# A change to a kernel

A Trainium2 kernel in raw Bass. Each change is traced through the code before it is run; then its result is given, and at the end why.

## The inputs

From the reference program:

~~~python
kernel_name = 'mk_perceiver_d2_seqx_r8_e969d4'
~~~

The reference program's inputs, by name, type and shape:

~~~text
x: float32 [16, 64, 256]
ctx_512: float32 [16, 128, 64]
L0_xattn_Wq: float32 [2048, 256]
L0_xattn_w_kc_q: float32 [16, 128, 192]
L0_xattn_w_kc_kv: float32 [16, 128, 64]
L0_xattn_W_qr: float32 [16, 192, 64]
L0_xattn_W_kr: float32 [16, 64, 64]
L0_xattn_Wo: float32 [256, 2048]
L0_attn_Wq: float32 [256, 256]
L0_attn_Wk: float32 [256, 256]
L0_attn_Wv: float32 [256, 256]
L0_attn_Wo: float32 [256, 256]
L0_ffn_SU_ug: float32 [256]
L0_ffn_SU_dp: float32 [1024]
L0_ffn_Wscale_ug: float32 [2048]
L0_ffn_Wscale_dp: float32 [256]
L0_ffn_W_up: float32 [1024, 256]
L0_ffn_W_gate: float32 [1024, 256]
L0_ffn_W_down: float32 [256, 1024]
L1_xattn_Wq: float32 [256, 256]
L1_xattn_Wkv_expand: float32 [512, 64]
L1_xattn_Wout: float32 [256, 256]
L1_attn_W_qkv: float32 [8192, 256]
L1_attn_W_z: float32 [4096, 256]
L1_attn_W_a: float32 [32, 256]
L1_attn_W_b: float32 [32, 256]
L1_attn_conv_w: float32 [8192, 4]
L1_attn_A_log: float32 [32]
L1_attn_dt_bias: float32 [32]
L1_attn_norm_w: float32 [128]
L1_attn_W_out: float32 [256, 4096]
L1_ffn_gate_w: float32 [32, 256]
L1_ffn_Wg: float32 [32, 96, 256]
L1_ffn_Wu: float32 [32, 96, 256]
L1_ffn_Wd: float32 [32, 256, 96]
~~~

## The kernel

This version passes the check below. Parts that the changes do not touch are left out, as marked.

~~~python
import numpy as np
import concourse.bass as bass
from concourse import mybir
from contextlib import ExitStack
F32 = mybir.dt.float32
ALU = mybir.AluOpType
ACT = mybir.ActivationFunctionType
AX = mybir.AxisListType
P = 128
B, S, D = 16, 64, 256
TILES = B * S // P
DC = D // P
# ... lines 13 to 19 left out
HK, HV, DK = 16, 32, 128
# ... lines 21 to 37 left out
        return np.repeat(np.sin(f), 2, axis=-1), np.repeat(np.cos(f), 2, axis=-1)
# ... lines 39 to 69 left out
def build(nc, d, out):
    root = ExitStack()
    with root:
# ... lines 73 to 98 left out
        acc, th = flow[:, 0, :, :], flow[:, 1, :, :]
        PS = root.enter_context(nc.psum_tensor("PS", [P, 8, 512], F32))
# ... lines 101 to 123 left out
def phase1(nc, d, sb, semaphores, C, over, X, HT, PS, con, carrier, bn, mv, ve, rstd, hn, kvr, kvT, ctT, TTd, W2, weights, early, b1, q):
# ... lines 125 to 127 left out
    with ExitStack() as ctx:
# ... lines 129 to 148 left out
        def qbank(f, t):
            return 2 + 3 * f + t
        def view(ap):
            return ap.rearrange("p (b s) -> p b s", s=S)
        with nc.Block() as block:
# ... lines 154 to 364 left out
            def _(v):
# ... lines 366 to 417 left out
                def butterfly(k):
                    flat = dn[:, :, :].rearrange("p c n -> p (c n)")
                    src, dst = ((flat, b1[:, 0, :]), (b1[:, 0, :], b1[:, 1, :]), (b1[:, 1, :], flat))[k]
                    a0 = src.rearrange("p (g two n) -> p g two n", two=2, n=D << k)
# ... lines 422 to 446 left out
def phase2(nc, d, sb, semaphores, C, over, each, X, HT, PS, carrier, bn, mv, ve, rstd, hn, kvr, kvT, ctT, TTd, W2, weights, early, yA, acc, th, b1, q):
# ... lines 448 to 450 left out
    with ExitStack() as ctx:
# ... lines 452 to 487 left out
        wk, wv, wz, wc, wo, nw, wab, al, dtb = early
        with nc.Block() as block:
# ... lines 490 to 501 left out
            def _(pe):
# ... lines 503 to 555 left out
                def project(t, a):
                    p, n = at(t)
                    wq = aw[:, :, 0:D] if a == 0 else xw[:, :, 0:D]
                    pe.wait_ge(s[f"hT{p}"], n * 4 + 2 * a + 1)
                    for c in range(DC):
                        for k in range(DC):
                            mm = pe.matmul(PS[:, 2 * p, c * P:(c + 1) * P], wq[:, k, c * P:(c + 1) * P], hT[:, p, k, :],
                                           start=(k == 0), stop=(k == DC - 1))
                    for c in range(DC):
                        if a == 0:
                            for k in range(DC):
                                mm = pe.matmul(PS[:, 2 * p, D + c * P:D + (c + 1) * P], aw[:, k, D + c * P:D + (c + 1) * P], hT[:, p, k, :],
                                               start=(k == 0), stop=(k == DC - 1))
                        else:
                            mm = pe.matmul(PS[:, 2 * p, D + c * P:D + (c + 1) * P], xkv[:, c * P:(c + 1) * P],
                                           ctT[:, t, :, :], start=True, stop=True)
                    mm.then_inc(s[f"qk{p}"], 1)
                    if a == 0:
                        for k in range(DC):
                            mm = pe.matmul(PS[:, 2 * p + 1, 0:D], hT[:, p, k, :], aw[:, k, 2 * D:3 * D], start=(k == 0), stop=(k == DC - 1))
                    else:
                        mm = pe.matmul(PS[:, 2 * p + 1, 0:D], ctT[:, t, :, :].rearrange("p b s -> p (b s)"), xkv[:, D:2 * D], start=True, stop=True)
                    mm.then_inc(s[f"vm{p}"], 1)
                def scores(t, a):
                    p, n = at(t)
                    pe.wait_ge(s[f"kb{p}"], n * 2 + a + 1)
                    pe.wait_ge(s[f"vv{p}"], (n * 2 + a) * 4 + 4)
                    for c in range(DC):
                        for b in range(2):
                            for r in range(2):
                                rows = slice(64 * r, 64 * r + 64)
                                mm = pe.matmul(PS[64 * b:64 * b + S, 2 * p + r, c * 256:(c + 1) * 256], qT[rows, p, c, b * S:(b + 1) * S],
                                               keys(p)[rows, 2 * c + b, :, :].rearrange("p h s -> p (h s)"), start=True, stop=True)
                    mm.then_inc(s[f"sc{p}"], 1)
# ... lines 590 to 605 left out
                def project_out(t, a):
                    p, n = at(t)
                    wo = aw[:, :, 3 * D:4 * D] if a == 0 else xw[:, :, D:2 * D]
# ... lines 609 to 686 left out
            def _(a):
# ... lines 688 to 752 left out
                def tanh(t, b):
                    p, n = at(t)
                    a.wait_ge(s[f"ug{p}"], n * 2 + b + 1)
                    a.activation(b2[:, p, b * 512:(b + 1) * 512], bank(p, 1), ACT.Tanh, scale=0.5).then_inc(s[f"th{p}"], 1)
# ... lines 757 to 810 left out
            def _(v):
# ... lines 812 to 869 left out
                def w_conv(k):
                    for i in range(3):
                        a0 = acc[:, k % 2, :].rearrange("p (b s) -> p b s", s=S)[:, :, i + 1:S]
                        p0 = PS[:, k % 2, :].rearrange("p (b s) -> p b s", s=S)[:, :, 0:S - 1 - i]
# ... lines 874 to 916 left out
def phase3(nc, d, sb, semaphores, C, over, each, X, HT, PS, carrier, early, yA, acc, th, bn, mv, ve, rstd, hn, wg0):
    TK = B * S
    with ExitStack() as ctx:
        ga = sb(ctx, "ga", [P, TILES, 2 * HV])
        wk, wv, wz, wc, wo, nw, wab, al, dtb = early
# ... lines 922 to 939 left out
        so = sb(ctx, "so", [P, 2, TK])
        ogT = sb(ctx, "ogT", [P, 2, TK])
        z2 = sb(ctx, "z2", [P, TILES, 2, DK])
# ... lines 943 to 953 left out
        T = sb(ctx, "T", [P, 2, TILES, S])
# ... lines 955 to 957 left out
        Ms = sb(ctx, "Ms", [P, 2, TILES, S])
        V = sb(ctx, "V", [P, 2, TILES, DK])
# ... lines 960 to 972 stand in the diff
        def qbank(h, q):
            return PLACE[q] % 2 if h == 0 else QB[q]
        def flows(h, q):
            return PLACE[q] % 2 if h == 0 else q % 2
# ... lines 977 to 979 left out
        def wide(b0):
            return PS[:, b0:b0 + 2, :].rearrange("p k n -> p (k n)")
        def bank(k):
            return PS[:, k, :].rearrange("p (n s) -> p n s", s=S)
        def pairs(c):
            return wide(2).rearrange("p (n c t) -> p n c t", c=2, t=S)[:, :, c, :]
        def obank(hv):
            return 4 if hv == 0 else 6
        def zbank(j, m):
            if j == 0:
                return (5, 7, 5, 5)[m]
            return ZB[m] if j < LAST else (1, 0, 1, 0)[m]
# ... lines 992 to 1001 left out
        with nc.Block() as block:
            @block.sync
            def _(sp):
# ... lines 1005 to 1012 left out
                def load_out(h):
                    o = KW + VW + ZW
                    sp.dma_start(wo[:, :, :].rearrange("p c n -> p (c n)"), head(h)[:, o:o + 2 * D]).then_inc(s["oin"], 16)
                def load_taps(h):
                    sp.dma_start(wc[:, h % 2, :], head(h)[:, KW + VW + ZW + 2 * D:]).then_inc(s["cin"], 16)
# ... lines 1018 to 1052 left out
                def step(j):
# ... lines 1054 to 1068 left out
                    if j > 0:
                        sp.wait_ge(s["wo"], j * 2)
# ... lines 1071 to 1076 left out
                sp.sem_inc(s["conv"], 3 * AHEAD)
# ... lines 1078 to 1083 left out
                sp.dma_start(wg0[:, :, :, :, :], d["moe_gu"][:, 0:PIECE, :, :, :]).then_inc(s["gin"], 16)
                for j in range(HK):
                    step(j)
                sp.wait_ge(s["gin"], 16)
            @block.tensor
            def _(pe):
                def project(h, q):
                    c, f = q // 2, q % 2
                    if q == 0:
                        pe.wait_ge(s["win"], h * 16 + 16)
                    if q == 4:
                        pe.wait_ge(s["vin"], h * 16 + 16)
                    if h == 0:
                        pe.wait_ge(s["conv"], 3 * PLACE[q] - 3)
                    elif q == 7:
                        pe.wait_ge(s["conv"], h * 24 + 21)
                    elif q >= 2:
                        pe.wait_ge(s["conv"], h * 24 + q * 3 - 3)
                    elif h == 1:
                        pe.wait_ge(s["conv"], (21, 24)[q])
# ... lines 1104 to 1110 stand in the diff
                        mm = pe.matmul(PS[:, qbank(h, q), :], w[:, o:o + DK], HT[:, k, f * 512:(f + 1) * 512],
                                       start=(k == 0), stop=(k == DC - 1))
                    mm.then_inc(s["pj"], 1)
                def project_z(j, m):
                    if m == 0:
                        pe.wait_ge(s["zin"], j * 16 + 16)
                    if j == 0 and m == 0:
                        pe.wait_ge(s["ab_v"], 2)
                    elif j == 0 and m == 1:
                        pe.wait_ge(s["e"], 2)
                    elif j == 0:
# ... lines 1122 to 1129 stand in the diff
                        n = 2 * m + w
                        for k in range(DC):
                            mm = pe.matmul(PS[:, zbank(j, m), w * 256:(w + 1) * 256], HT[:, k, n * P:(n + 1) * P],
                                           wz[:, k * 2 * DK:(k + 1) * 2 * DK], start=(k == 0), stop=(k == DC - 1))
                    mm.then_inc(s["zz"], 1)
                def place(hv, b):
                    return 64 * b if hv == 0 else 64 * (1 - b)
                def decay_sums(h):
                    for hv in range(2):
                        pe.wait_ge(s["gm"], h * 2 + hv + 1)
                        if hv == 0 and h == 1:
                            pe.wait_ge(s["e"], 2)
                            pe.wait_ge(s["z2"], 2)
                        elif hv == 0 and h == 2:
                            pe.wait_ge(s["gz"], 1)
                        elif hv == 0 and h > 2:
                            pe.wait_ge(s["xa"], h * 2 - 4)
                        if h == 0:
                            pe.matmul(PS[:, 6 + hv, :], C("after"), flat(gm[:, hv, :, :]), start=True, stop=True).then_inc(s["dps"], 1)
                    if h > 0:
                        for c in range(4):
                            for b in range(2):
                                for hv in range(2):
                                    r, w = slice(64 * b, 64 * b + S), slice(place(hv, b), place(hv, b) + S)
# ... lines 1154 to 1160 stand in the diff
                    if h > 1:
                        pe.wait_ge(s["ogs"], h * 2 - 3)
                    for n in range(TILES):
                        for b in range(2):
                            o = n * P + b * S
# ... lines 1166 to 1171 stand in the diff
                        pe.wait_ge(s["ogs"], h * 2 - 2)
                    for n in range(TILES):
                        for b in range(2):
                            o = n * P + b * S
                            mm = pe.matmul(PS[64 * b:64 * b + S, 2 + n // 4, (n % 4) * P:(n % 4 + 1) * P], y(0, 1, o, S)[:, 0, :],
                                           y(0, 2, o, S), start=True, stop=True)
                    mm.then_inc(s["kk"], 1)
                def turn_v(h, hv):
                    pe.wait_ge(s["y"], h * NQ + 6 + 2 * hv)
                    if hv == 1:
                        pe.wait_ge(s["vc"], h * 2 + 1)
                    elif h < 2:
                        pe.wait_ge(s["av"], h * 2 + 2)
                        pe.wait_ge(s["pd"], h * 2 + 2)
                    else:
                        pe.wait_ge(s["xa"], h * 2 - 3)
                    for n in range(TILES):
                        mm = pe.transpose(PS[:, 2 + n // 4, (n % 4) * P:(n % 4 + 1) * P], y(2 + hv, 3 + hv, n * P, P)[:, 0, :], C("ident"))
                    mm.then_inc(s["vt"], 1)
                def cross(j):
                    pe.wait_ge(s["t16"], j * 64 + 64)
                    if j + 1 < HK:
                        pe.wait_ge(s["e"], j * 2 + 4)
                    else:
                        pe.wait_ge(s["xa"], j * 2 - 2)
# ... lines 1197 to 1203 left out
                def grow(j):
                    pe.wait_ge(s["xs"], j * 3 + 2)
# ... lines 1206 to 1212 left out
                    mm.then_inc(s["yy"], 1)
                def lower_cross(j):
                    pe.wait_ge(s["tu"], j + 1)
                    pe.wait_ge(s["todd"], j * 64 + 64)
                    for n in range(TILES):
                        for b in range(2):
                            for hv in range(2):
                                r, w = slice(64 * b, 64 * b + S), place(hv, b)
                                mm = pe.matmul(PS[w:w + S, 6 + hv, n * 2 * SUB:(n + 1) * 2 * SUB], AT[r, j % 2, hv, n, :], T[r, hv, n, 0:2 * SUB],
# ... lines 1222 to 1227 stand in the diff
                    if j + 1 < HK:
                        pe.wait_ge(s["dg"], j * 2 + 3)
                    else:
                        pe.wait_ge(s["ogs"], j * 2)
                    for n in range(TILES):
                        for b in range(2):
                            for hv in range(2):
                                r, w = slice(64 * b, 64 * b + S), place(hv, b)
                                mm = pe.matmul(PS[w:w + S, 4 + hv, n * S:(n + 1) * S], T[r, hv, n, :], PT[r, j % 2, hv, n, :],
                                               start=(n == 0), stop=(n == TILES - 1))
                    mm.then_inc(s["mt"], 2)
                def correct(j):
                    pe.wait_ge(s["xs"], j * 3 + 3)
                    pe.wait_ge(s["zs"], j + 1)
# ... lines 1242 to 1247 left out
                    mm.then_inc(s["ct"], 1)
                def outs(j):
                    pe.wait_ge(s["mss"], j * 2 + 2)
                    pe.wait_ge(s["vc"], j * 2 + 2)
# ... lines 1252 to 1260 left out
                def turn_out(g, hv):
                    pe.wait_ge(s[f"og{hv}"], g + 1)
                    if hv == 1:
                        if g < LAST:
                            pe.wait_ge(s["vc"], g * 2 + 4)
                        else:
                            pe.wait_ge(s["xa"], g * 2 - 1)
# ... lines 1268 to 1270 left out
                    mm.then_inc(s["ogt"], 1)
                def project_out(g, m):
                    if m == 0:
                        pe.wait_ge(s["ogs"], g * 2 + 2)
                        pe.wait_ge(s["wof"], g + 1)
# ... lines 1276 to 1278 left out
                    if m == 2 and g < LAST:
                        pe.wait_ge(s["gz"], g * 2 + 3)
                    if m == 2 and g == LAST:
                        pe.wait_ge(s["xa"], g * 2)
                    for w in range(2):
                        n = 2 * m + w
                        for hv in range(2):
                            mm = pe.matmul(PS[:, wbank(m), w * D:(w + 1) * D], ogT[:, hv, n * P:(n + 1) * P], wo[:, hv, :],
                                           start=(hv == 0), stop=(hv == 1))
                    if m % 2:
                        mm.then_inc(s["wo"], 1)
                def step(j):
                    h, g = j + 1, j - 1
                    project(h, 0)
                    project(h, 1)
                    turn_v(j, 1)
                    decay_sums(h)
                    project(h, 2)
                    project(h, 3)
                    turn_out(g, 0)
# ... lines 1299 to 1315 stand in the diff
                        project_out(g, m)
                    turn_v(h, 0)
# ... lines 1318 to 1323 left out
                project_ab()
                project(0, 1)
# ... lines 1326 to 1332 stand in the diff
                project_z(0, 1)
                turn_v(0, 0)
                def first():
                    project(1, 0)
                    turn_v(0, 1)
                    project(1, 1)
                    project_z(0, 2)
                    decay_sums(1)
                    project(1, 2)
                    project_z(0, 3)
# ... lines 1343 to 1349 stand in the diff
                    mix(0)
                    project(1, 6)
                    correct(0)
                    project(1, 7)
                    outs(0)
                    turn_v(1, 0)
                def last():
                    j, g = LAST, LAST - 1
                    turn_v(j, 1)
                    project_z(j, 0)
                    turn_out(g, 0)
                    project_z(j, 1)
                    turn_out(g, 1)
                    cross(j)
                    project_z(j, 2)
# ... lines 1365 to 1383 left out
            def _(a):
                def tap(h, q):
                    c, f = q // 2, q % 2
                    if q == 0:
                        a.wait_ge(s["cin"], h * 16 + 16)
                    a.wait_ge(s["pj"], nth(h, q) + 1)
                    a.wait_ge(s["y"], nth(h, q) - 1)
                    a.activation(acc[:, flows(h, q), :], PS[:, qbank(h, q), :], ACT.Copy, scale=wc[:, h % 2, 4 * c + 3:4 * c + 4]).then_inc(s["tap"], 1)
                def tanh(h, q):
                    a.wait_ge(s["conv"], nth(h, q) * 3 + 3)
                    a.activation(th[:, flows(h, q), :], acc[:, flows(h, q), :], ACT.Tanh, scale=0.5).then_inc(s["th"], 1)
                def tanh_z(j, m):
                    a.wait_ge(s["zz"], j * 4 + m + 1)
                    if j * 4 + m >= 2:
                        a.wait_ge(s["z2"], j * 4 + m - 1)
                    a.activation(thz[:, m % 2, :], PS[:, zbank(j, m), :], ACT.Tanh, scale=0.5).then_inc(s["zt"], 1)
# ... lines 1400 to 1405 left out
                def keep_X(j):
                    a.wait_ge(s["x"], j * 2 + 1)
                    for c in range(2):
                        a.activation(Xs[:, :, c * SUB:(c + 1) * SUB].rearrange("p (h n) s -> p h n s", h=2),
                                     PS[:, 6:8, 0:256].rearrange("p h (n c s) -> p h n c s", c=2, s=SUB)[:, :, :, c, :], ACT.Copy,
                                     scale=C("rows")[:, c:c + 1]).then_inc(s["xs"], 1)
                def keep_lower(j):
                    a.wait_ge(s["x"], j * 2 + 2)
                    a.activation(flat2(Xs[:, :, :]).rearrange("p (h n) -> p h n", h=2), PS[:, 6:8, 0:256], ACT.Copy, scale=C("rows")[:, 2:3]).then_inc(s["xs"], 1)
                def keep_Z(j):
                    a.wait_ge(s["mt"], j * 2 + 2)
                    a.activation(matrices(Zs[:, :, :, :]), wide(4).rearrange("p (m s) -> p m s", s=S)[:, :, 2 * SUB:S],
                                 ACT.Copy).then_inc(s["zs"], 1)
# ... lines 1419 to 1426 stand in the diff
                        a.wait_ge(s["o"], h * 2 - 2 + hv + 1)
                    if hv == 0:
                        a.activation(flat(V[:, 0, :, :]), wide(2), ACT.Copy).then_inc(s["vc"], 1)
                    else:
                        a.activation(flat(V[64:P, 1, :, :]), wide(2)[0:64, :], ACT.Copy)
                        a.activation(flat(V[0:64, 1, :, :]), wide(2)[64:P, :], ACT.Copy).then_inc(s["vc"], 1)
                def swap_scale(h):
                    a.wait_ge(s["rr"], h * 3 + 3)
                    if h > 1:
                        a.wait_ge(s["mss"], h * 2 - 2)
                    a.activation(skx[64:P, h % 2, :], sk[0:64, h % 2, :], ACT.Copy)
                    a.activation(skx[0:64, h % 2, :], sk[64:P, h % 2, :], ACT.Copy).then_inc(s["sx"], 1)
                def scale_wo(g):
                    a.wait_ge(s["oin"], g * 16 + 16)
                    a.activation(wo[:, :, :], wo[:, :, :], ACT.Copy, scale=nw[:, :]).then_inc(s["wof"], 1)
                def keep_out(g, hv):
                    a.wait_ge(s["ogt"], g * 2 + hv + 1)
                    if g > 0:
                        a.wait_ge(s["wo"], g * 2)
                    a.activation(ogT[:, hv, :], wide(4 if hv == 0 else 2), ACT.Copy).then_inc(s["ogs"], 1)
                def step(j):
                    h, g = j + 1, j - 1
                    tap(h, 0)
                    tap(h, 1)
# ... lines 1451 to 1482 stand in the diff
                a.activation(al[:, :], al[:, :], ACT.Exp).then_inc(s["ab_a"], 1)
                tap(0, 1)
# ... lines 1485 to 1489 left out
                tap(0, 3)
                tanh(0, 1)
                tanh(0, 3)
                tap(0, 5)
                tanh(0, 5)
# ... lines 1495 to 1498 left out
                tap(0, 6)
                tanh(0, 6)
# ... lines 1501 to 1503 left out
                a.activation(gs[0:64, :, :], other[64:P], ACT.Copy).then_inc(s["gsw"], 1)
# ... lines 1505 to 1510 left out
                def first():
# ... lines 1512 to 1514 left out
                    tanh(1, 0)
                    tanh_z(0, 2)
                    decays(1)
                    tap(1, 2)
                    tanh(1, 1)
                    tanh_z(0, 3)
                    tap(1, 3)
                    tanh(1, 2)
                    tap(1, 4)
                    tanh(1, 3)
                    keep_X(0)
                    tanh(1, 4)
                    tap(1, 5)
                    tanh(1, 5)
                    keep_lower(0)
                    keep_Z(0)
                    tap(1, 6)
                    tanh(1, 6)
# ... lines 1533 to 1539 stand in the diff
                    j, g = LAST, LAST - 1
                    keep_v(j, 1)
                    tanh_z(j, 0)
                    keep_out(g, 0)
                    tanh_z(j, 1)
                    keep_out(g, 1)
                    scale_wo(g)
                    keep_X(j)
                    tanh_z(j, 2)
# ... lines 1549 to 1555 stand in the diff
                    step(j)
                last()
                scale_wo(LAST)
                keep_out(LAST, 0)
            @block.gpsimd
            def _(g):
                g.memset(T[:, :, :, :], 0.0).then_inc(s["zero"], 1)
                g.memset(TT16[:, :, :, :], 0.0).then_inc(s["zero"], 1)
# ... lines 1564 to 1567 left out
                def decays(h):
                    if h > 0:
                        g.wait_ge(s["dps"], h * 2)
                    for hv in range(2):
                        g.wait_ge(s["gj"], h * 2 + 2)
                        g.tensor_tensor(gm[:, hv, :, :], over(C("upper"), TILES), each(gj[:, h % 2, :, hv], S), ALU.mult).then_inc(s["gm"], 1)
                def clear(j):
                    g.wait_ge(s["mt"], j * 2 + 2)
                    g.memset(T[:, :, :, :], 0.0).then_inc(s["zero"], 1)
                def factors(h):
                    par = h % 2
                    g.wait_ge(s["rk"], h * 2 + 1)
                    for hv in range(2):
                        g.tensor_tensor(dd[:, hv, :], gj[:, par, :, 2 + hv], rk[:, par, :], ALU.mult).then_inc(s["rr"], 1)
                    for hv in range(2):
                        g.wait_ge(s["rr"], h * 3 + 1 + hv)
                        g.wait_ge(s["e"], h * 2 + hv + 1)
# ... lines 1585 to 1590 stand in the diff
                            g.wait_ge(s["pd"], h * 2)
                        g.tensor_tensor(Et[:, hv, :, :], Ed[:, hv, :, :], over(C("upper"), TILES), ALU.mult).then_inc(s["et"], 1)
                    g.tensor_tensor(sk[:, par, :], nm[:, 0:TILES], C("phalf"), ALU.pow).then_inc(s["rr"], 1)
                def substitute(h):
                    if h > 0:
                        g.wait_ge(s["d3"], h * 16)
                    g.tensor_copy(ti[:, 0, :, :], C("eye16").rearrange("p (t s) -> p t s", s=SUB)).then_inc(s["sub"], 1)
                    g.wait_ge(s["sin"], h * 128 + 128)
                    for c in range(SUB - 1):
                        n, m = SUB - 1 - c, c + 1
                        t = tm[:, 0:n * m].rearrange("p (i k) -> p i k", k=m)
                        g.wait_ge(s["sub"], h * NS + 2 * c + 1)
                        g.tensor_tensor(t, each(sy[:, c, c + 1:SUB], m), over(ti[:, 0, c, 0:m], n), ALU.mult).then_inc(s["sub"], 1)
                        g.wait_ge(s["sub"], h * NS + 2 * c + 2)
                        g.tensor_tensor(ti[:, 0, c + 1:SUB, 0:m], ti[:, 0, c + 1:SUB, 0:m], t, ALU.subtract).then_inc(s["sub"], 1)
                    g.wait_ge(s["sub"], h * NS + NS - 1)
                    g.tensor_copy(ti[:, 1, :, :], ti[:, 0, :, :].rearrange("p t s -> p s t")).then_inc(s["sub"], 1)
                def gates(j):
                    g.wait_ge(s["ms"], j * 3 + 3)
                    g.tensor_tensor(ms[:, :, :].rearrange("p h n -> p (h n)"), ms[:, :, :].rearrange("p h n -> p (h n)"),
                                    C("mhalf")[:, 0:2 * TILES], ALU.pow).then_inc(s["fz"], 1)
                    g.wait_ge(s["fz"], j + 1)
                    for hv in range(2 if j < LAST else 1):
                        g.wait_ge(s["gz"], j * 2 + 2 - hv)
                        g.tensor_tensor(dl[:, hv, :, :], dl[:, hv, :, :], each(ms[:, hv, :], DK), ALU.mult).then_inc(s[f"og{hv}"], 1)
                g.wait_ge(s["ab_a"], 1)
                g.tensor_scalar(eb, eb, 1.0, None, ALU.add).then_inc(s["ab_b"], 1)
# ... lines 1618 to 1622 left out
                g.tensor_tensor(av, av, ea, ALU.add).then_inc(s["ab_p"], 1)
# ... lines 1624 to 1629 left out
                    g.tensor_tensor(gm[:, hv, :, :], over(C("upper"), TILES), each(gj[:, 0, :, hv], S), ALU.mult).then_inc(s["gm"], 1)
                g.wait_ge(s["ab_r"], 1)
# ... lines 1632 to 1637 stand in the diff
                substitute(0)
                for j in range(HK):
                    if j > 0:
# ... lines 1641 to 1671 stand in the diff
                    if h > 0:
                        if q == 0:
                            v.wait_ge(s["kk"], h)
                        if q == 4 or q == 6:
                            v.wait_ge(s["vt"], h * 2 - 1 + (q - 4) // 2)
                    k = flows(h, q)
                    v.scalar_tensor_tensor((yA, yB)[f][:, c, :], th[:, k, :], 1.0, acc[:, k, :],
                                           ALU.add, ALU.mult).then_inc(s["y"], 1)
                def silu_z(j, m):
                    v.wait_ge(s["zt"], j * 4 + m + 1)
                    if m == 0 and j > 0:
# ... lines 1683 to 1691 stand in the diff
                        v.wait_ge(s["rr"], h * 3)
                    v.wait_ge(s["dg"], h * 2 + 2)
                    v.tensor_reduce(nm[:, :], matrices(dg[:, :, :, :]), AX.X, ALU.add).then_inc(s["nr"], 1)
                    v.wait_ge(s["nr"], h + 1)
                    v.tensor_scalar(nm[:, :], nm[:, :], 4e-12, None, ALU.max).then_inc(s["nm"], 1)
                    v.wait_ge(s["nm"], h + 1)
                    v.reciprocal(rk[:, h % 2, :], nm[:, 0:TILES]).then_inc(s["rk"], 1)
                    v.tensor_scalar(eq[:, h % 2, :], nm[:, TILES:2 * TILES], 1e-6, None, ALU.mult).then_inc(s["rk"], 1)
                def make_A(h, hv):
                    v.wait_ge(s["kk"], h + 1)
                    if h > 1:
                        v.wait_ge(s["mt"], h * 2 - 2)
# ... lines 1704 to 1708 left out
                def update(j):
                    v.wait_ge(s["yy"], j + 1)
                    t = T[:, :, :, :].rearrange("p h n (a c s) -> p h n a c s", a=2, c=2)[:, :, :, :, 0, :].rearrange("p h n a s -> p h (n a) s")
                    v.tensor_tensor(t, t, PS[:, 6:8, 256:512].rearrange("p h (m s) -> p h m s", s=SUB), ALU.subtract).then_inc(s["tu"], 1)
                def keep_M(j, hv):
                    v.wait_ge(s["ct"], j + 1)
                    if hv == 1:
                        v.wait_ge(s["sx"], j + 1)
                    scale = (sk, skx)[hv]
                    v.tensor_tensor(Ms[:, hv, :, :], bank(4 + hv), each(scale[:, j % 2, :], S), ALU.mult).then_inc(s["mss"], 1)
                def residual(g, m):
                    v.wait_ge(s["wo"], g * 2 + m + 1)
# ... lines 1721 to 1733 stand in the diff
                def level(j):
                    v.wait_ge(s["ms"], j * 3 + 2)
                    v.wait_ge(s["rk"], j * 2 + 2)
                    v.scalar_tensor_tensor(ms[:, :, :], ms[:, :, :], 1.0 / (4 * DK * DK), over(eq[:, j % 2, :], 2), ALU.mult, ALU.add).then_inc(s["ms"], 1)
                def step(j):
                    h, g = j + 1, j - 1
                    conv(h, 0)
                    conv(h, 1)
                    silu(h, 0)
                    silu(h, 1)
                    conv(h, 2)
                    conv(h, 3)
# ... lines 1746 to 1778 stand in the diff
                v.tensor_scalar(bv, ps[:, :, HV:2 * HV], -1.0, 80.0, ALU.mult, ALU.min).then_inc(s["ab_v"], 1)
                conv(0, 1)
                conv(0, 3)
                silu(0, 1)
                silu(0, 3)
# ... lines 1784 to 1789 stand in the diff
                for hv in range(2):
                    make_A(0, hv)
                silu(0, 6)
                for hv in range(2):
                    make_P(0, hv)
                silu_z(0, 0)
                conv(0, 7)
                silu_z(0, 1)
                silu(0, 7)
                def first():
                    conv(1, 0)
                    conv(1, 1)
                    silu(1, 0)
                    silu_z(0, 2)
                    conv(1, 2)
                    silu(1, 1)
                    silu_z(0, 3)
                    conv(1, 3)
# ... lines 1808 to 1813 stand in the diff
                    conv(1, 5)
                    silu(1, 5)
                    make_A(1, 0)
                    make_A(1, 1)
                    conv(1, 6)
                    silu(1, 6)
                    make_P(1, 0)
                    make_P(1, 1)
                    for hv in range(2):
                        keep_M(0, hv)
# ... lines 1824 to 1831 stand in the diff
                    j, g = LAST, LAST - 1
                    silu_z(j, 0)
                    silu_z(j, 1)
                    update(j)
                    silu_z(j, 2)
                    silu_z(j, 3)
# ... lines 1838 to 1844 stand in the diff
                    gate(j, 0)
                    v.wait_ge(s["fz"], j + 1)
                    v.wait_ge(s["gz"], j * 2 + 2)
                    v.tensor_tensor(dl[:, 1, :, :], dl[:, 1, :, :], each(ms[:, 1, :], DK), ALU.mult).then_inc(s["og1"], 1)
                    residual(g, 1)
                def keep_second_out():
                    v.wait_ge(s["ogt"], LAST * 2 + 2)
                    v.wait_ge(s["wo"], LAST * 2)
                    v.tensor_copy(ogT[:, 1, :], wide(2)).then_inc(s["ogs"], 1)
                def stats(t):
                    v.bn_stats(bn[:, t, :], X[:, t, :]).then_inc(s["nst"], 1)
                    v.wait_ge(s["nst"], 2 * t + 1)
                    v.memset(carrier[:, :], 0.0)
                    v.bn_aggr(mv[:, t, :], bn[:, t, :]).then_inc(s["nst"], 1)
# ... lines 1859 to 1864 left out
                v.wait_ge(s["xa"], LAST * 2 + 1)
                for t in range(4):
                    stats(t)
                v.wait_ge(s["nst"], 8)
                v.tensor_scalar(ve[:, :, 0], mv[:, :, 1], 1e-5, None, ALU.add).then_inc(s["nst"], 1)
                residual(LAST, 1)
                v.wait_ge(s["nrt"], 1)
                for t in range(4):
                    v.tensor_scalar(hn[:, t, :], X[:, t, :], mv[:, t, 0:1], rstd[:, t, :], ALU.subtract, ALU.mult)
def phase4(nc, d, sb, semaphores, C, over, each, X, HT, PS, carrier, bn, mv, ve, rstd, hn, wg0, out):
# ... lines 1875 to 1880 left out
    with ExitStack() as ctx:
# ... lines 1882 to 1896 left out
        def acc(t):
# ... lines 1898 to 1904 left out
        with nc.Block() as block:
# ... lines 1906 to 2006 left out
            def _(a):
# ... lines 2008 to 2017 left out
                def tanh(i):
                    a.wait_ge(s["gu"], i + 1)
                    if i >= 2:
                        a.wait_ge(s["y"], 2 * i - 3)
                    a.activation(th[:, i % 2, :], PS[:, 2 * (i % 2), :], ACT.Tanh, scale=0.5).then_inc(s["th"], 1)
# ... lines 2023 to 2125 left out
def layouts(i):
# ... lines 2127 to 2153 left out
    wo = chunks(T(g["L1_attn_W_out"].T))
# ... lines 2155 to 2185 left out
~~~

## The check

Each version is built for the chip and then run in the instruction-level simulator with its race detector on. The run must end, and the outputs must be finite and agree with the reference within bounds. A version can fail by a data race, a semaphore race, a deadlock, NaN or inf, wrong values, a read of memory that it has not written, or a refusal by the build. The simulator fills memory that was never written with NaN and refuses most reads of bytes that still belong to an earlier tile.

## Change 1, to the kernel above

~~~diff
--- before.py
+++ after.py
@@ -960,13 +960,13 @@
         dl = sb(ctx, "dl", [P, 2, TILES, DK])
         ms = sb(ctx, "ms", [P, 2, TILES])
         s = semaphores(ctx, "ab_mm ab_v ab_a ab_p ab_b ab_g ab_r win vin zin cin oin nin nws pj tap conv th y zz zt z2 u16 qq kk dg nr nm rr rk gj gm dps e ed et av pd "
-                            "d1 sin sub d3 t16 x xs yy tu mt zs ct mss o us ms gz fz og0 og1 ogt ogs wo xa todd gsw wof vt vc zero sx gin nst nrt nap", "p3_")
+                            "d1 sin sub d3 t16 x xs yy tu mt zs ct mss o us0 us1 ms gz fz og0 og1 ogt ogs wo xa todd gsw wof vt vc zero sx gin nst nrt nap", "p3_")
         NQ = 8
         NS = 2 * SUB
         QB = (0, 1, 0, 1, 0, 1, 0, 0)
         AHEAD = 3
         PLACE = (0, 3, 1, 4, 2, 5, 6, 7)
-        ZB = (1, 1, 0, 1)
+        ZB = (1, 1, 1, 0)
         LAST = HK - 1
         def nth(h, q):
             return h * NQ + (PLACE[q] if h == 0 else q)
@@ -1104,7 +1104,7 @@
                     elif h == 2:
                         pe.wait_ge(s["conv"], (48, 42)[q])
                     elif h > 2:
-                        pe.wait_ge(s["z2"], h * 4 + q - 5)
+                        pe.wait_ge(s["z2"], h * 4 - 4)
                     w = wk if q < 4 else wv
                     for k in range(DC):
                         o = k * 2 * DK + (c % 2) * DK
@@ -1122,8 +1122,8 @@
                         pe.wait_ge(s["z2"], (1, 3)[m - 2])
                     elif j == LAST:
                         pe.wait_ge(s["z2"], j * 4 + max(0, m - 1))
-                    elif m == 1 or m == 3:
-                        pe.wait_ge(s["z2"], j * 4 + (m + 1) // 2)
+                    elif m == 1 or m == 2:
+                        pe.wait_ge(s["z2"], j * 4 + m)
                     else:
                         pe.wait_ge(s["conv"], j * 24 + (42 if m == 0 else 48))
                     for w in range(2):
@@ -1154,7 +1154,7 @@
                                     mm = pe.matmul(PS[r, 6 + hv, c * P:(c + 1) * P], C("after")[w, w], flat(gm[w, hv, :, :])[:, c * P:(c + 1) * P],
                                                    start=True, stop=True)
                         mm.then_inc(s["dps"], 2)
-                def scores(h):
+                def scores_q(h):
                     pe.wait_ge(s["y"], h * NQ + (4 if h > 0 else 5))
                     if h > 0:
                         pe.wait_ge(s["dg"], h * 2)
@@ -1166,6 +1166,7 @@
                             mm = pe.matmul(PS[64 * b:64 * b + S, 4, n * S:(n + 1) * S], y(1, 2, o, S)[:, 0, :], y(1, 2, o, S)[:, 0, :],
                                            start=True, stop=True)
                     mm.then_inc(s["qq"], 1)
+                def scores_k(h):
                     if h == 1:
                         pe.wait_ge(s["vc"], 2)
                     if h > 1:
@@ -1222,6 +1223,8 @@
                                                start=True, stop=True)
                     mm.then_inc(s["x"], 1)
                 def mix(j):
+                    pe.wait_ge(s["tu"], j + 1)
+                    pe.wait_ge(s["todd"], j * 64 + 64)
                     pe.wait_ge(s["pd"], j * 2 + 2)
                     if j == 0:
                         pe.wait_ge(s["z2"], 4)
@@ -1299,17 +1302,18 @@
                     cross(j)
                     turn_out(g, 1)
                     project(h, 4)
+                    project(h, 5)
+                    scores_q(h)
                     grow(j)
-                    scores(h)
-                    project(h, 5)
+                    scores_k(h)
                     project(h, 6)
+                    mix(j)
                     lower_cross(j)
-                    mix(j)
                     project_z(j, 0)
+                    project(h, 7)
                     correct(j)
-                    project(h, 7)
+                    project_z(j, 1)
                     outs(j)
-                    project_z(j, 1)
                     project_z(j, 2)
                     project_z(j, 3)
                     for m in range(4):
@@ -1326,7 +1330,8 @@
                 project(0, 3)
                 project(0, 5)
                 decay_sums(0)
-                scores(0)
+                scores_q(0)
+                scores_k(0)
                 project(0, 6)
                 project_z(0, 0)
                 project(0, 7)
@@ -1343,7 +1348,8 @@
                     project(1, 3)
                     project(1, 4)
                     cross(0)
-                    scores(1)
+                    scores_q(1)
+                    scores_k(1)
                     grow(0)
                     project(1, 5)
                     lower_cross(0)
@@ -1419,8 +1425,8 @@
                 def square_o(j, hv):
                     a.wait_ge(s["o"], j * 2 + hv + 1)
                     if j > 0:
-                        a.wait_ge(s["ms"], j * 3 - 2 + hv)
-                    a.activation(so[:, hv, :], wide(obank(hv)), ACT.Square).then_inc(s["us"], 1)
+                        a.wait_ge(s["ms"], j * 3 - 1 - hv)
+                    a.activation(so[:, hv, :], wide(obank(hv)), ACT.Square).then_inc(s[f"us{hv}"], 1)
                 def keep_v(h, hv):
                     a.wait_ge(s["vt"], h * 2 + hv + 1)
                     if h > 0:
@@ -1451,32 +1457,32 @@
                     keep_v(j, 1)
                     tanh(h, 0)
                     tanh(h, 1)
+                    tap(h, 2)
                     decays(h)
-                    tap(h, 2)
                     tap(h, 3)
                     keep_out(g, 0)
                     tanh(h, 2)
                     keep_X(j)
+                    keep_out(g, 1)
                     tanh(h, 3)
                     tap(h, 4)
-                    keep_out(g, 1)
+                    tap(h, 5)
                     tanh(h, 4)
-                    tap(h, 5)
                     tap(h, 6)
+                    tanh(h, 5)
+                    scale_wo(g)
+                    tanh_z(j, 0)
+                    keep_Z(j)
                     keep_lower(j)
-                    keep_Z(j)
-                    tanh(h, 5)
-                    tanh_z(j, 0)
+                    tanh(h, 6)
                     tap(h, 7)
-                    scale_wo(g)
                     tanh_z(j, 1)
+                    tanh(h, 7)
+                    square_o(j, 1)
+                    tanh_z(j, 2)
+                    tanh_z(j, 3)
                     square_o(j, 0)
-                    tanh_z(j, 2)
-                    square_o(j, 1)
-                    tanh(h, 6)
-                    tanh_z(j, 3)
                     swap_scale(h)
-                    tanh(h, 7)
                     keep_v(h, 0)
                 a.wait_ge(s["ab_v"], 2)
                 a.activation(eb, bv, ACT.Exp).then_inc(s["ab_a"], 1)
@@ -1533,7 +1539,7 @@
                     swap_scale(1)
                     tap(1, 7)
                     tanh(1, 7)
-                    for hv in range(2):
+                    for hv in (1, 0):
                         square_o(0, hv)
                     keep_v(1, 0)
                 def last():
@@ -1549,7 +1555,7 @@
                     keep_lower(j)
                     keep_Z(j)
                     tanh_z(j, 3)
-                    for hv in range(2):
+                    for hv in (1, 0):
                         square_o(j, hv)
                 first()
                 for j in range(1, LAST):
@@ -1585,6 +1591,8 @@
                         if h > 0:
                             g.wait_ge(s["av"], h * 2)
                         g.tensor_tensor(Ed[:, hv, :, :], E[:, hv, :, :], each(dd[:, hv, :], S), ALU.mult).then_inc(s["ed"], 1)
+                def masked(h):
+                    par = h % 2
                     for hv in range(2):
                         g.wait_ge(s["ed"], h * 2 + hv + 1)
                         if h > 0:
@@ -1632,6 +1640,7 @@
                 g.tensor_copy(gj[:, 0, :, 2:4], ga[:, :, HV:HV + 2]).then_inc(s["gj"], 1)
                 g.wait_ge(s["gj"], 2)
                 factors(0)
+                masked(0)
                 g.wait_ge(s["gsw"], 1)
                 pick(1)
                 decays(1)
@@ -1641,31 +1650,33 @@
                         gates(j - 1)
                     if j + 1 < HK:
                         factors(j + 1)
+                    if 0 < j and j + 1 < HK:
+                        clear(j)
                     if j + 2 < HK:
                         pick(j + 2)
                         decays(j + 2)
+                    if j + 1 < HK:
+                        masked(j + 1)
+                        substitute(j + 1)
                     if j == 0:
-                        substitute(1)
                         clear(0)
-                    elif j + 1 < HK:
-                        clear(j)
-                        substitute(j + 1)
                 gates(LAST)
                 g.wait_ge(s["nst"], 9)
                 g.tensor_tensor(rstd[:, :, 0], ve[:, :, 0], C("mhalf")[:, 0:4], ALU.pow).then_inc(s["nrt"], 1)
             @block.vector
             def _(v):
+                def conv_tap(h, q, k):
+                    c, sh = q // 2, k + 1
+                    a0 = acc[:, flows(h, q), :].rearrange("p (b s) -> p b s", s=S)[:, :, sh:S]
+                    p0 = PS[:, qbank(h, q), :].rearrange("p (b s) -> p b s", s=S)[:, :, 0:S - sh]
+                    if k == 0:
+                        v.wait_ge(s["tap"], nth(h, q) + 1)
+                    else:
+                        v.wait_ge(s["conv"], nth(h, q) * 3 + k)
+                    v.scalar_tensor_tensor(a0, p0, wc[:, h % 2, 4 * c + 2 - k:4 * c + 3 - k], a0, ALU.mult, ALU.add).then_inc(s["conv"], 1)
                 def conv(h, q):
-                    c, f = q // 2, q % 2
                     for k in range(3):
-                        sh = k + 1
-                        a0 = acc[:, flows(h, q), :].rearrange("p (b s) -> p b s", s=S)[:, :, sh:S]
-                        p0 = PS[:, qbank(h, q), :].rearrange("p (b s) -> p b s", s=S)[:, :, 0:S - sh]
-                        if k == 0:
-                            v.wait_ge(s["tap"], nth(h, q) + 1)
-                        else:
-                            v.wait_ge(s["conv"], nth(h, q) * 3 + k)
-                        v.scalar_tensor_tensor(a0, p0, wc[:, h % 2, 4 * c + 2 - k:4 * c + 3 - k], a0, ALU.mult, ALU.add).then_inc(s["conv"], 1)
+                        conv_tap(h, q, k)
                 def silu(h, q):
                     c, f = q // 2, q % 2
                     v.wait_ge(s["th"], nth(h, q) + 1)
@@ -1683,9 +1694,10 @@
                         v.wait_ge(s["gz"], j * 2)
                     v.scalar_tensor_tensor(z2[:, 2 * m:2 * m + 2, :, :].rearrange("p n h c -> p (n h c)"), thz[:, m % 2, :], 1.0,
                                            PS[:, zbank(j, m), :], ALU.add, ALU.mult).then_inc(s["z2"], 1)
-                def norms(h):
+                def norm_q(h):
                     v.wait_ge(s["qq"], h + 1)
                     v.tensor_tensor(dg[:, 1, :, :], bank(4), over(C("eye"), TILES), ALU.mult).then_inc(s["dg"], 1)
+                def norms(h):
                     v.wait_ge(s["kk"], h + 1)
                     v.tensor_tensor(dg[:, 0, :, :], pairs(0), over(C("eye"), TILES), ALU.mult).then_inc(s["dg"], 1)
                     if h > 0:
@@ -1721,13 +1733,13 @@
                     v.tensor_tensor(X[:, 4 * m:4 * m + 4, :], X[:, 4 * m:4 * m + 4, :],
                                     PS[:, wbank(2 * m):wbank(2 * m) + 2, :].rearrange("p k (w c) -> p (k w) c", w=2), ALU.add).then_inc(s["xa"], 1)
                 def sum_o(j, hv):
-                    v.wait_ge(s["us"], j * 2 + hv + 1)
-                    if hv == 0 and j > 0:
+                    v.wait_ge(s[f"us{hv}"], j + 1)
+                    if hv == 1 and j > 0:
                         v.wait_ge(s["fz"], j)
                         v.wait_ge(s["og1"], j)
                     v.tensor_reduce(ms[:, hv, :], so[:, hv, :].rearrange("p (n c) -> p n c", c=DK), AX.X, ALU.add).then_inc(s["ms"], 1)
                 def gate(j, hv):
-                    v.wait_ge(s["us"], j * 2 + hv + 1)
+                    v.wait_ge(s[f"us{hv}"], j + 1)
                     v.wait_ge(s["z2"], j * 4 + 4)
                     v.tensor_tensor(dl[:, hv, :, :], wide(obank(hv)).rearrange("p (n c) -> p n c", c=DK),
                                     z2[:, :, hv, :], ALU.mult).then_inc(s["gz"], 1)
@@ -1746,33 +1758,38 @@
                     silu(h, 2)
                     silu(h, 3)
                     conv(h, 4)
+                    conv_tap(h, 5, 0)
+                    norm_q(h)
+                    conv_tap(h, 5, 1)
+                    silu(h, 4)
                     update(j)
                     norms(h)
-                    silu(h, 4)
-                    conv(h, 5)
+                    conv_tap(h, 5, 2)
                     conv(h, 6)
                     make_A(h, 0)
                     make_A(h, 1)
+                    silu(h, 5)
+                    silu_z(j, 0)
                     for hv in range(2):
                         keep_M(j, hv)
-                    silu(h, 5)
-                    silu_z(j, 0)
-                    conv(h, 7)
+                    conv_tap(h, 7, 0)
+                    silu_z(j, 1)
+                    conv_tap(h, 7, 1)
+                    conv_tap(h, 7, 2)
                     make_P(h, 0)
                     make_P(h, 1)
-                    silu_z(j, 1)
-                    sum_o(j, 0)
+                    silu(h, 6)
                     silu_z(j, 2)
+                    sum_o(j, 1)
                     silu_z(j, 3)
                     gate(j, 1)
-                    sum_o(j, 1)
-                    level(j)
-                    silu(h, 6)
+                    sum_o(j, 0)
+                    gate(j, 0)
                     if g >= 0:
                         residual(g, 0)
                         residual(g, 1)
                     silu(h, 7)
-                    gate(j, 0)
+                    level(j)
                 ps = PS[:, 5, :].rearrange("p (n h) -> p n h", n=TILES)
                 v.wait_ge(s["ab_mm"], 1)
                 v.tensor_tensor(av, ps[:, :, 0:HV], over(dtb[:, :], TILES), ALU.add).then_inc(s["ab_v"], 1)
@@ -1784,6 +1801,7 @@
                 v.wait_ge(s["ab_b"], 1)
                 v.reciprocal(ga[:, :, HV:2 * HV], eb).then_inc(s["ab_r"], 1)
                 conv(0, 5)
+                norm_q(0)
                 norms(0)
                 silu(0, 5)
                 conv(0, 6)
@@ -1808,6 +1826,7 @@
                     silu(1, 2)
                     silu(1, 3)
                     conv(1, 4)
+                    norm_q(1)
                     norms(1)
                     update(0)
                     silu(1, 4)
@@ -1824,8 +1843,8 @@
                     conv(1, 7)
                     silu(1, 7)
                     gate(0, 1)
+                    sum_o(0, 1)
                     sum_o(0, 0)
-                    sum_o(0, 1)
                     level(0)
                     gate(0, 0)
                 def last():
@@ -1838,7 +1857,7 @@
                     for hv in range(2):
                         keep_M(j, hv)
                     residual(g, 0)
-                    for hv in range(2):
+                    for hv in (1, 0):
                         sum_o(j, hv)
                     level(j)
                     gate(j, 1)
~~~

### Trace

1. Hunks in diff order:
   - Semaphore `us` becomes `us0`/`us1`. `ZB` becomes (1,1,1,0).
   - The `project` wait for h > 2 becomes `z2 >= h*4-4` (banks 0/1).
   - `project_z` waits: m = 1,2 use `z2`; m = 0,3 use `conv`.
   - `scores` splits into `scores_q` (bank 4) and `scores_k` (banks 2,3).
   - `mix` gains the `tu` and `todd` waits.
   - PE `step`: project 5 and scores_q move before grow, and mix moves before lower_cross. project 7 and project_z(j, 1) also move. The PE prologue and `first` use the split scores.
   - `square_o`: new `ms` threshold, increments `us{hv}`. ACT `step` is reordered, with square order 1,0 there and in `first`/`last`.
   - GpSimd: `factors` splits off `masked`. `clear(j)` (memset of `T`) moves earlier for 0 < j.
   - DVE: `conv_tap`, `norm_q`, `sum_o`/`gate` on `us0`/`us1`, step reordered, sums in order 1,0.

2. Do banks 0 and 1 stay exclusive in a middle step? Take j = 5, h = 6.
   - project(6,5) writes bank 1 after conv >= 144+12, which is q3 done. project(6,6) writes bank 0 after conv >= 159, which is q4 done.
   - project_z(5,0) writes bank 1 after conv >= 120+42 = 162 = 6*24+18, so q5 is done.
   - project(6,7) writes bank 0 after conv >= 165, so q6 is done.
   - z(5,1) and z(5,2) write bank 1 after z2 >= 21 and 22, the previous z each time. z(5,3) writes bank 0 after conv >= 168, so q7 is done.
   - Next step, project(7,0) and project(7,1) wait z2 >= 24, all four z of j = 5.
   - For h = 2 the old waits remain, and j = 0 z tiles are in banks 5 and 7. At LAST, z(15,0) and z(15,1) wait z2 >= 60, which covers z(14,3) in bank 0.
   - All of these are ordered.

3. Do the `ms` and `us` counts match the new order? Per j, `ms` rises by sum_o(j,1), sum_o(j,0), then level.
   - `so[:,1]` is free at (j-1)*3+1 = 3j-2, and `square_o(j,1)` waits 3j-1-1 = 3j-2.
   - `so[:,0]` is free at 3j-1, and `square_o(j,0)` waits 3j-1.
   - sum_o(j,1) comes first and carries `fz >= j` and `og1 >= j`, so gates(j-1) is finished with `ms`.
   - Each `us{hv}` has one increment per j, and waits are for j+1. This closes with `v.wait_ge(s[f"us{hv}"], j + 1)`.

4. Can the reordered step deadlock? Take j = 1, h = 2.
   - scores_q(2) needs y >= 20, which is silu(2,3). It also needs ogs >= 1, which is keep_out(0,0), placed before tap(2,4) on ACT.
   - norm_q(2) follows conv_tap(2,5,0), whose tap needs project(2,5), earlier on PE.
   - update(1) needs grow(1), which needs keep_X(1). norms(2) needs scores_k, which needs ogs >= 2 from keep_out(0,1), before tanh 3.
   - mix(1) needs dg >= 5 from norm_q(2), plus tu and pd >= 4.
   - keep_Z and keep_lower follow tanh_z(1,0), whose project_z needs only conv q5.
   - correct then feeds keep_M. make_P(2) waits on masked(2), which follows clear(1) and needs only mt >= 4.
   - decays(3) needs dps >= 6, and decay_sums(0), (1) and (2) give 6.
   - outs(1) feeds square_o(1,1). After that come tanh_z 2, then tanh_z 3, then square_o(1,0), and DVE consumes them in the matching order.
   - No cycle is visible in the printed lines.

5. Is `mix` allowed before `lower_cross` with respect to PSUM and `T` being ready?
   - `mix(j)` reads all of `T[r, hv, n, :]`, and the added waits `tu >= j+1` and `todd >= j*64+64` cover the update and the DMA writes.
   - It writes banks 4,5, and `dg >= 2j+3` covers norm_q's read of bank 4.
   - lower_cross writes banks 6,7 columns 0:256, whose last reader keep_X precedes via `xs` in grow.
   - The start of `mix` is sound.

6. What relied on `mt` coming after `lower_cross`? Users of `mt` are keep_Z, make_A and clear.
   - keep_Z reads only what mix wrote.
   - make_A(h) writes `AT[h%2]`, last read by lower_cross(h-2). It also waits `kk >= h+1`, from scores_k(h), which PE issues after that lower_cross. The Trainium skill's TensorE page states that matmuls complete in program order, so this closes.
   - clear(j) does `g.wait_ge(s["mt"], j * 2 + 2)` and then `g.memset(T[:, :, :, :], 0.0)`. Is any reader of `T` still behind that signal?

7. Trace j = 1 on PE: `mix(1)` ends with `mm.then_inc(s["mt"], 2)`, making mt 4 after mix(0)'s 2.
   - Then `lower_cross(1)` issues its 32 matmuls. Each has moving operand `T[r, hv, n, 0:2 * SUB]`, and completion is signalled on `x` (value 4).
   - GpSimd in iteration 1 runs gates(0), factors(2), then clear(1), because `if 0 < j and j + 1 < HK`. clear(1) waits mt >= 4, which the last matmul of mix meets before lower_cross completes.
   - The memset covers all of `T`, including columns 0:32.

8. Does an earlier GpSimd wait imply lower_cross(1)?
   - gates(0) waits ms >= 3, from level(0) in `first`.
   - factors(2) waits rk >= 5, from norms(2), which needs kk from scores_k(2), ahead of mix(1) on PE. It also waits on `e`, from the ACT decays(2), and on av >= 4, from make_A(1)-era work.
   - None of these depends on x >= 4, keep_lower(1) or ct. No wait in clear names `x` or `xs`.
   - Order on PE puts lower_cross after the increment, so it cannot carry an edge to the memset. In the old order lower_cross preceded mix, so mt did cover both.
   - The write of `T` by GpSimd and the read by TensorE are unordered, for each j from 1 to 14. If the memset lands first, lower_cross multiplies by zeros.

9. Is `first` affected? There lower_cross(0) is issued before mix(0), and clear(0) follows substitute(1), so mt >= 2 still covers the last reader. The fault starts at j = 1. `last` issues no clear, since `j + 1 < HK` is false.

10. Remaining places.
    - masked(h) keeps its `ed` and `pd` waits and defines its own `par`. The `dg` count keeps order q then k.
    - conv_tap has the same thresholds as the old loop. norm_q and silu between its taps touch other `acc` slots or buffers.
    - swap_scale and scale_wo keep their own waits.

11. Weighing: banks, counts and progress close. The one fault is the memset of `T` released by `mt` while lower_cross(j) still has to read `T`. Its ordering is missing on every schedule, and GpSimd can already be parked at that wait. A race detector should report it in step j = 1, before any output is compared. The forecast is a data race on `T`.

Verdict before the run: it fails with a data race (chance of passing: 5 in 100).

### Result

The version failed with a data race.

~~~text
RaceCondition: Single-core race (core 0)
WRITE(T) without proper synchronization with prior op READ(T) which is PE instruction #2397, but this WRITE is only synchronized with PE instructions through #2396.
Prior Instruction I-5761 :  PE Matmult wait:S[p3_todd]>=128 out=[dt.float32@PS_set+3072:[[4096, 64], [1, 32]]] in=[dt.float32@T_set:[[1024, 64], [1, 32]], dt.float32@AT_set+1024:[[2048, 64], [1, 64]]] start_tensor_calc=True stop_tensor_calc=True tile_size=(64, 64) tile_position=(0, 0) 
Current Instruction I-12661 :  PL Memset wait:S[p3_mt]>=4 out=[dt.float32@T_set:[[1024, 128], [1, 1024]]] mode=Const constant=0  update:S[p3_zero]++1
~~~

## Trying a fix

Steps 7 and 8 found it: instruction I-12661, the Memset of T behind `p3_mt` >= 4, is ordered only through PE #2396, while #2397, a Matmult of `lower_cross(1)`, still reads T. A repair must make `clear` wait for `x` as well as `mt`.

~~~diff
--- before.py
+++ after.py
@@ -1580,4 +1580,5 @@
                 def clear(j):
                     g.wait_ge(s["mt"], j * 2 + 2)
+                    g.wait_ge(s["x"], j * 2 + 2)
                     g.memset(T[:, :, :, :], 0.0).then_inc(s["zero"], 1)
                 def factors(h):
~~~

`cross(j)` and `lower_cross(j)` each raise `x` once, so 2j+2 covers every T read of `lower_cross(j)`, while `mt` still covers `mix(j)`, which comes last in `first`. No deadlock should follow: `lower_cross` waits only for `tu` and `todd`, which `mix` already needed. Later increments of `x` come from the same engine in order. The remaining risk is a second fault in the large reordering, perhaps in left-out lines, that this race hid. Chance of passing: 77 in 100.

The patched version passed the check.

The pass confirms that waiting for `x` as well as `mt` orders the memset after both late readers of `T`, and that no other fault stops the check; the patched version was not run on a chip. It cures the fault. The new order of `mix` and `lower_cross` stays; only the overlap of `clear(j)` with `lower_cross(j)` is given up, which was the race. The `mt` wait is still needed at j = 0, where `mix(0)` comes last. The "must" in the try is too strict: a wait for `xs` >= 3j+3, which `keep_lower(j)` raises after its own wait for `x` >= 2j+2, would also order the memset after `lower_cross(j)`.

## Why change 1 failed

The rule comes from the code and the message: a wait covers only work up to the increments it counts. Before the change `lower_cross(j)` preceded `mix(j)` on PE, so the `mt` wait in `clear(j)` covered both readers of `T`.

On a chip the engines run independently, as the Trainium skill's architecture page says, so the memset could zero `T` under the matmuls: real harm is possible, not run.

The trace in hindsight. The forecast was right. Steps 6 to 8 decided it, and they hold: step 6 asked which reader of `T` lay behind `mt`, step 7 placed `lower_cross(1)` after `mt` reaches 4, and step 8 found no other wait on the GpSimd path that covers it.

Step 6 on `AT` rests partly on left-out lines of `make_A`. Step 8's reading of `e` and `av` also rests on left-out increments, and "make_A(1)-era work" is a guess; the message confirms that neither supplied an ordering.

Step 4 overstates three points, harmlessly. DVE does not consume in the matching order: ACT runs `square_o(j, 1)` before `tanh_z(j, 2)`, while DVE runs `silu_z(j, 2)` before `sum_o(j, 1)`. `project_z(1, 0)` needs more than the conv of q5: it also waits on `zin` and stands behind `mix(1)` and `lower_cross(1)` on PE. `masked(2)` needs more than `mt` >= 4: it also waits on `ed` and `pd`, and stands behind `pick(3)` and `decays(3)` on GpSimd.

The pass of the patched version settles the deadlock question of step 4 and the bank and count questions of steps 2 and 3 for the simulator. The trace named no second fault, and none showed.

To carry over. When two readers of one buffer swap places on an engine, list every writer released by the semaphore of the formerly last reader, and check that each is also ordered after the reader that now comes last, by a wait on that reader's semaphore or through another chain of waits.
